# A change to a kernel

A Trainium2 kernel in raw Bass. Each change is traced through the code before it is run; then its result is given, and at the end why.

## The inputs

The reference program's inputs, by name, type and shape:

~~~text
x: float32 [32, 128, 512]
ctx_2048: float32 [32, 128, 512]
mask_BxS2_bk0: bool [32, 128]
L0_attn_wq: float32 [512, 512]
L0_attn_wk: float32 [512, 512]
L0_attn_wv: float32 [512, 512]
L0_attn_wout: float32 [512, 512]
L0_attn_lambda_q1: float32 [64]
L0_attn_lambda_q2: float32 [64]
L0_attn_lambda_k1: float32 [64]
L0_attn_lambda_k2: float32 [64]
L0_attn_subln_weight: float32 [128]
L0_ffn_gate_weight: float32 [128, 512]
L0_ffn_gate_up_proj: float32 [48, 384, 512]
L0_ffn_down_proj: float32 [48, 512, 192]
L0_ffn_old_to_new: int32 [128]
~~~

## The kernel

This version passes the check below. Parts that the changes do not touch are left out, as marked.

~~~python
import math
from contextlib import ExitStack
import numpy as np
import concourse.bass as bass
from concourse import mybir
FP32 = mybir.dt.float32
FP32R = mybir.dt.float32r
BF16 = mybir.dt.bfloat16
I32 = mybir.dt.int32
U8 = mybir.dt.uint8
ALU = mybir.AluOpType
ACT = mybir.ActivationFunctionType
AX = mybir.AxisListType
P = 128
NB = 32
DM = 512
KC = DM // P
NH2 = 8
HALF = 64
NF = HALF // 2
H = NH2 // 2
M = 128
NEXP = 128
E = 48
INTER = 192
CAP = 192
HS = CAP // 2
T = NB * P
EPS = 1e-5
INV_SCALING = float(P) ** 0.5
XSCALE = float(DM) ** -0.5
LAMBDA_INIT = 0.8 - 0.6 * math.exp(-0.3 * 12)
BIG = 1e30
TOKEN = DM + E
ROW = TOKEN + 1
SLOTS = CAP * E
class Batch:
    def __init__(self, pair, off, limit):
        self.pair, self.off, self.limit = pair, off, limit
        self.parity = off % 2
        self.half = pair + off // 2
        self.index = 2 * pair + off
    def exists(self):
        return not isinstance(self.pair, int) or 0 <= self.index < self.limit
    def first(self):
        return isinstance(self.pair, int) and self.index == 0
    def is_(self, n):
        return isinstance(self.pair, int) and self.index == n
    def back(self, n):
        return Batch(self.pair, self.off - n, self.limit)
    def next(self):
        return Batch(self.pair, self.off + 1, self.limit)
class Steps:
    def __init__(self, sem, names):
        self.sem, self.names = sem, names.split()
    def after(self, b, name):
        return len(self.names) * b.index + self.names.index(name) + 1
def moved(b, per_batch):
    return b.half * (16 * per_batch) + 16 * per_batch
def decoder_layer(nc, x, ctx_rows, ctx_t, mask, weights, lambdas, subln, gate, gate_up, down_proj,
                  old_to_new, cos_sin, out):
    records = nc.dram_tensor("slot_records", (SLOTS, ROW), FP32, kind="Internal").ap()
    stack = ExitStack()
    with stack:
        def sb(name, shape, dt=FP32):
            return stack.enter_context(nc.sbuf_tensor(name, shape, dt))
        def sem(name):
            return stack.enter_context(nc.semaphore(name))
# ... lines 69 to 71 left out
        W_Q, W_K, W_V, W_OUT = range(4)
# ... lines 73 to 88 left out
        neg_half = sb("neg_half", [P, H])
        o2n_i = sb("o2n_i", [NEXP, 1], I32)
        o2n_f = sb("o2n_f", [NEXP, 1])
        expert_iota = sb("expert_iota", [P, E])
        is_new = sb("is_new", [NEXP, E])
        absent_bias = sb("absent_bias", [P, E])
        slot_base = sb("slot_base", [P, E])
        token_ids = sb("token_ids", [P, NB], I32)
        x_ln = sb("x_ln", [P, 2, DM])
        qk_both = sb("qk_both", [P, 4 * DM])
        st1 = sb("st1", [P, 6])
        mv1 = sb("mv1", [P, 2])
        rstd1 = sb("rstd1", [P, 1])
        shift1 = sb("shift1", [P, 1])
        xn1 = sb("xn1", [P, 2, DM])
        xn1_high = sb("xn1_high", [P, KC, P], FP32R)
        xn1_low = sb("xn1_low", [P, KC, P], FP32R)
        qk_cos = qk_both[:, 0:2 * DM].rearrange("p (g r f) -> p g r f", r=2, f=NF)
        qk_sin = qk_both[:, 2 * DM:4 * DM].rearrange("p (g r f) -> p g r f", r=2, f=NF)
        qk_rot = sb("qk_rot", [P, 2 * NH2, 2, NF])
        q_t = sb("q_t", [P, H, P])
        k_t = sb("k_t", [P, H, P])
        v_sb = sb("v_sb", [P, 2, DM])
        neg_max = sb("neg_max", [P, 2, H])
        neg_max_s = sb("neg_max_s", [P, 2, H])
        probs = sb("probs", [P, 2, H, P])
        prob_sum = sb("prob_sum", [P, 2, H])
        coef = sb("coef", [P, 2, H])
        weighted = sb("weighted", [P, H, P])
        diff = sb("diff", [P, H, P])
        diff_t = sb("diff_t", [P, H, P])
        squares = sb("squares", [P, H, P])
        sq_sum = sb("sq_sum", [P, H])
        sq_mean = sb("sq_mean", [P, H])
        rstd_h = sb("rstd_h", [P, H])
        heads = sb("heads", [P, H, P])
        heads_t = sb("heads_t", [P, H, P])
        heads_high = sb("heads_high", [P, H, P], FP32R)
        heads_low = sb("heads_low", [P, H, P], FP32R)
        x_res = sb("x_res", [P, 2, DM])
        x1 = sb("x1", [P, 2, DM])
        st2 = sb("st2", [P, 6])
        mv2 = sb("mv2", [P, 2])
        rstd2 = sb("rstd2", [P, 1])
        xn2 = sb("xn2", [P, DM])
        xn2_t = sb("xn2_t", [P, KC, P])
        ctx_sb = sb("ctx_sb", [M, 2, DM])
        ctx_t_sb = sb("ctx_t_sb", [P, 2, KC, M])
        mask_bias = sb("mask_bias", [P, M])
        xscore_kept = sb("xscore_kept", [P, M])
        xscore = sb("xscore", [P, M])
        xneg_max = sb("xneg_max", [P, 1])
        xshifted = sb("xshifted", [P, M])
        xprobs = sb("xprobs", [P, M])
        xsum = sb("xsum", [P, 1])
        xprobs_t = sb("xprobs_t", [M, P])
        xinv = sb("xinv", [P, 1])
        xcoef = sb("xcoef", [P, 1])
        x2 = sb("x2", [P, 2, DM])
        st3 = sb("st3", [P, 6])
        mv3 = sb("mv3", [P, 2])
        rstd3 = sb("rstd3", [P, 1])
        row = sb("row", [P, 2, ROW])
        xn3_t = sb("xn3_t", [P, KC, P])
        logits = sb("logits", [P, E])
        top8 = sb("top8", [P, 8])
        rest = sb("rest", [P, E])
        chosen = sb("chosen", [P, E], BF16)
        lneg_max = sb("lneg_max", [P, 1])
        lexp = sb("lexp", [P, E])
        lexp_chosen = sb("lexp_chosen", [P, E])
        wsum = sb("wsum", [P, 1])
        winv = sb("winv", [P, 1])
        taken = sb("taken", [P, E])
        pos = sb("pos", [P, E])
        fits = sb("fits", [P, E])
        address = sb("address", [P, E])
        key = sb("key", [P, E])
        slot8 = sb("slot8", [P, 8])
        no_slot = sb("no_slot", [P, 8])
        slot_idx = sb("slot_idx", [P, 2, 8], I32)
        gu_sb = sb("gu_sb", [P, 2, KC, 2 * INTER])
        dn_both = sb("dn_both", [P, 2, 2 * DM])
        dn_sb, dn2_sb = dn_both[:, :, 0:DM], dn_both[:, :, DM:2 * DM]
        assert 2 * (INTER - P) == P
        blank = dn_both[0:HS, :, :].rearrange("p e n -> p (e n)")[:, 0:2 * ROW]
        slot_table = sb("slot_table", [HS, E * 2], I32)
        scatter_idx = sb("scatter_idx", [HS, 2, 2], I32)
        rows = w_raw[0:HS, :, :, :].rearrange("p a c n -> p (a c n)")[:, 0:4 * ROW]\
            .rearrange("p (e h n) -> p e h n", e=2, h=2)
        weight_of = [sb("weight_even", [HS, 2]), sb("weight_odd", [HS, 2])]
        def split_buffers(w):
            flat = w[:, :, :, :].rearrange("p m c n -> p (m c n)")
            at = 0
            for parts, *shape in ((P, 2, KC, 2 * INTER), (P, 2, KC, CAP), (P, 2, 1, DM), (P, 2, 1, DM),
                                  (P, 2, 1, CAP), (P, 2, 1, CAP)):
                size = int(np.prod(shape))
                yield flat[0:parts, at:at + size].rearrange("p (e c n) -> p e c n", e=2, c=shape[1])
                at += size
        gu_high, rows_high, dn_high, dn2_high, h1_high, h2_both = split_buffers(w_high)
        gu_low, rows_low, dn_low, dn2_low, h1_low, _ = split_buffers(w_low)
        h2_high, h2_low = h2_both[0:INTER - P], h2_both[INTER - P:P]
        silu1 = sb("silu1", [P, CAP])
        silu2 = sb("silu2", [INTER - P, CAP])
        h1 = sb("h1", [P, CAP])
        h2 = sb("h2", [INTER - P, CAP])
        y = qk_both[0:HS, :].rearrange("p (e h n) -> p e h n", e=2, h=2)
        ps = stack.enter_context(nc.psum_tensor("ps", [P, 8, DM], FP32))
        bank_ta, bank_tb = ps[:, 0, :], ps[:, 1, :]
        banks_qk = ps[:, 2:4, :]
        bank_r = ps[:, 4, :]
        xscore_ps, logit_ps = bank_r[:, 0:M], bank_r[:, M:M + E]
        count_ps = bank_r[:, 2 * M:2 * M + 2 * E]
        bank_o = ps[:, 5, :]
        banks_s = ps[:, 6:8, :]
        bank_v = ps[:, 6, :]
        def blocks(bank):
            return bank.rearrange("p (c n) -> p c n", n=P)
        s_blank = sem("constants_filled")
        s_made = sem("constants_made")
        d_w = [sem(f"weights_loaded{m}") for m in range(4)]
        s_rope = sem("rope_table_loaded")
        s_split_a = sem("weights_high_made")
        s_split_v = sem("weights_low_made")
        s_late = sem("late_weights_loaded")
        once = Batch(0, 0, 1)
        setup_v = Steps(sem("setup_by_vector"), "prod sum old new gap lambda gate absent valid")
        setup_t = Steps(sem("setup_by_tensor"), "gate")
        setup_a = Steps(sem("setup_by_scalar"), "exp")
        s_blank_rec = sem("blank_record_made")
        s_empty = sem("empty_slots_written")
        s_spare = sem("spare_rows_written")
        d_xln = [sem("x_for_norm_loaded0"), sem("x_for_norm_loaded1")]
        d_xres = [sem("x_residual_loaded0"), sem("x_residual_loaded1")]
        d_ctx = [sem("context_loaded0"), sem("context_loaded1")]
        d_x2 = [sem("residual_stored0"), sem("residual_stored1")]
        d_slot = [sem("slots_scattered0"), sem("slots_scattered1")]
        ln1 = Steps(sem("norm1_vector"), "stats aggr eps shift")
        ln1_p = Steps(sem("norm1_pool"), "rstd")
        ln1_a = Steps(sem("norm1_scalar"), "normed")
        prj_t = Steps(sem("project_tensor"), "xT q qk v qT kT")
        prj_a = Steps(sem("project_scalar"), "xT v qT kT")
        prj_v = Steps(sem("project_vector"), "low")
        rope = Steps(sem("rope_vector"), "cos sin real imag_k")
        rope_p = Steps(sem("rope_pool"), "imag_q")
        att_t = Steps(sem("attend_tensor"), "scores diffT pv")
        hds_t = Steps(sem("heads_tensor"), "headsT")
        hds_a = Steps(sem("heads_scalar"), "headsT high")
        att_o = Steps(sem("attend_tensor_project"), "proj")
        att_a = Steps(sem("attend_scalar"), "exp diffT square")
        att_v = Steps(sem("attend_vector"), "max negmax inv coef weighted diff sqmean heads")
        att_l = Steps(sem("attend_vector_low"), "low")
        att_p = Steps(sem("attend_pool"), "rstd")
        crs_v = Steps(sem("cross_vector"), "x1 stats aggr eps normed kept score max shifted")
        crs_b = Steps(sem("cross_vector_bias"), "bias")
        crs_p = Steps(sem("cross_pool"), "rstd")
        crs_t = Steps(sem("cross_tensor"), "xT scores probsT readout")
        crs_a = Steps(sem("cross_scalar"), "xT exp probsT")
        out_v = Steps(sem("readout_vector"), "inv coef x2 stats aggr eps normed")
        out_p = Steps(sem("readout_pool"), "rstd")
        rte_t = Steps(sem("route_tensor"), "xT logits counts")
        rte_a = Steps(sem("route_scalar"), "xT exp")
        rte_v = Steps(sem("route_vector"), "logits top8 rest chosen negmax pos taken")
# ... lines 252 to 267 left out
        dwn_t = Steps(sem("down_tensor"), "y0 y1")
        dwn_i = Steps(sem("down_vector_index"), "index")
        dwn_v = Steps(sem("down_vector"), "y1")
        dwn_a = Steps(sem("down_scalar"), "y0")
        def raw(m):
            if m == 2:
                return gu_sb[:, :, :, :].rearrange("p e c n -> p (e c n)")[:, 0:KC * DM]\
                    .rearrange("p (c n) -> p c n", c=KC)
            return w_raw[:, m % 3, :, :]
        block = stack.enter_context(nc.Block())
        SKEW = {"norm": 0, "project": 1, "attend": 2, "cross": 3, "route": 4, "slots": 5}
        PAIRS, FIRST, LAST = (NB + 6) // 2, 4, NB // 2 - 1
        def turns(eng, turn, after_first=None):
            def trip(pair):
                for j in range(2):
                    turn({k: Batch(pair, j - s, NB) for k, s in SKEW.items()})
                    if after_first and isinstance(pair, int) and 2 * pair + j == 0:
                        after_first()
            for pair in range(FIRST):
                trip(pair)
            with eng.Fori(FIRST, LAST) as pair:
                trip(pair)
            for pair in range(LAST, PAIRS):
                trip(pair)
        ESKEW = {"gather": 0, "turn": 1, "up": 2, "down": 3}
        EPAIRS, EFIRST, ELAST = (E + 4) // 2, 3, E // 2
        def expert_turns(eng, turn):
            def trip(pair):
                for j in range(2):
                    turn({k: Batch(pair, j - s, E) for k, s in ESKEW.items()})
            for pair in range(EFIRST):
                trip(pair)
            with eng.Fori(EFIRST, ELAST) as pair:
                trip(pair)
            for pair in range(ELAST, EPAIRS):
                trip(pair)
        s_paced = {nc.vector.engine: sem("vector_paced"), nc.gpsimd.engine: sem("pool_paced"),
                   nc.scalar.engine: sem("scalar_paced")}
        def settled(eng):
            eng.sem_inc(s_paced[eng.engine], 1)
        @block.sync
        def _(sp):
            def load_first():
                for m in range(3):
                    sp.dma_start(raw(m), weights[m * P:(m + 1) * P, :, :]).then_inc(d_w[m], 16)
                    if m == 0:
                        sp.dma_start(rope_tab[:, :, :], cos_sin).then_inc(s_rope, 16)
                load_x(Batch(0, 1, NB))
            def load_late():
                for n in range(4):
                    sp.dma_start(lam_in[:, n, :], lambdas[n].partition_broadcast(P)).then_inc(s_late, 16)
                sp.dma_start(subln_sb[:, :], subln.rearrange("(p o) -> p o", o=1)).then_inc(s_late, 16)
                sp.dma_start(o2n_i[:, :], old_to_new.rearrange("(p o) -> p o", o=1)).then_inc(s_late, 16)
                sp.dma_start(gate_sb[:, :], gate).then_inc(s_late, 16)
                sp.dma_start(mask_sb[:, :], mask.partition_broadcast(P)).then_inc(s_late, 16)
                sp.wait_ge(s_split_v, 1)
                sp.dma_start(raw(3), weights[3 * P:4 * P, :, :]).then_inc(d_w[3], 16)
            def load_gate_up(e):
                if e.back(2).exists():
                    sp.wait_ge(wgu_v.sem, wgu_v.after(e.back(2), "low"))
                sp.dma_start(gu_sb[:, e.parity, :, :], gate_up[bass.ds(e.index * P, P), :, :])\
                  .then_inc(d_gu[e.parity], 16)
            def load_down(e):
                if e.back(2).exists():
                    sp.wait_ge(wdn_v.sem, wdn_v.after(e.back(2), "low2"))
                sp.dma_start(dn_both[:, e.parity, :], down_proj[bass.ds(e.index * P, P), :])\
                  .then_inc(d_dn[e.parity], 16)
            def load_rows(e):
                if e.back(2).exists():
                    sp.wait_ge(ffn_t.sem, ffn_t.after(e.back(2), "rowsT1"))
                    sp.wait_ge(ffn_w.sem, ffn_w.after(e.back(2), "weight"))
                sp.dma_start(rows[:, e.parity, :, :].rearrange("p h n -> p (h n)"),
                             records[bass.ds(e.index * CAP, CAP), :].rearrange("(p h) n -> p (h n)", h=2))\
                  .then_inc(d_rows[e.parity], 16)
            def load_experts():
                sp.wait_ge(s_split_v, 3)
                sp.wait_ge(s_spare, 16)
                sp.wait_ge(s_empty, 16)
                for off in range(2):
                    load_gate_up(Batch(0, off, E))
                    load_down(Batch(0, off, E))
            def load_x(n):
                if n.back(2).exists():
                    sp.wait_ge(ln1_a.sem, ln1_a.after(n.back(2), "normed"))
                sp.dma_start(x_ln[:, n.parity, :], x[bass.ds(n.index * P, P), :])\
                  .then_inc(d_xln[n.parity], 16)
            def turn(b):
                n, c, r = b["norm"].next(), b["cross"].next(), b["route"]
                if r.exists():
                    sp.wait_ge(out_p.sem, out_p.after(r, "rstd"))
                    sp.dma_start(out[bass.ds(r.index * P, P), :], x2[:, r.parity, :])\
                      .then_inc(d_x2[r.parity], 16)
                if n.exists() and not b["norm"].first():
                    load_x(n)
                if c.exists():
                    if c.back(2).exists():
                        sp.wait_ge(crs_v.sem, crs_v.after(c.back(2), "x1"))
                    sp.dma_start(x_res[:, c.parity, :], x[bass.ds(c.index * P, P), :])\
                      .then_inc(d_xres[c.parity], 16)
                    if c.back(2).exists():
                        sp.wait_ge(crs_t.sem, crs_t.after(c.back(2), "readout"))
                    sp.dma_start(ctx_t_sb[:, c.parity, :, :], ctx_t[bass.ds(c.index * P, P), :, :])\
                      .then_inc(d_ctx[c.parity], 16)
                    sp.dma_start(ctx_sb[:, c.parity, :], ctx_rows[bass.ds(c.index * M, M), :])\
                      .then_inc(d_ctx[c.parity], 16)
                if b["project"].first():
                    load_late()
                if b["slots"].is_(2):
                    load_experts()
            load_x(Batch(0, 0, NB))
            turns(sp, turn, load_first)
            for par in range(2):
                sp.wait_ge(d_slot[par], 16 * 8 * NB // 2)
            load_rows(Batch(0, 0, E))
            load_rows(Batch(0, 1, E))
            load_gate_up(Batch(1, 0, E))
            with sp.Fori(1, E // 2 - 1) as pair:
                for off in range(2):
                    load_gate_up(Batch(pair, off + 1, E))
                    load_rows(Batch(pair, off, E))
                    load_down(Batch(pair, off, E))
            load_gate_up(Batch(E // 2 - 1, 1, E))
            for off in range(2):
                load_rows(Batch(E // 2 - 1, off, E))
                load_down(Batch(E // 2 - 1, off, E))
            for par in range(2):
                sp.wait_ge(d_add[par], 16 * 2 * E // 2)
        @block.gpsimd
        def _(pool):
            pool.memset(ident[:, :], 0.0).then_inc(s_blank, 1)
            pool.memset(ones[:, :], 1.0)
            pool.memset(before_bf[:, :], 1.0).then_inc(s_blank, 1)
            pool.memset(neg_half[:, :], -0.5)
            pool.memset(blank, 0.0).then_inc(s_blank, 1)
            pool.iota(token_ids[:, :], [[P, NB]], base=0, channel_multiplier=1)
            pool.iota(expert_iota[:, :], [[1, E]], base=0, channel_multiplier=0,
                      allow_small_or_imprecise_dtypes=True)
            pool.iota(slot_base[:, :], [[CAP, E]], base=1, channel_multiplier=0,
                      allow_small_or_imprecise_dtypes=True)
            pool.memset(ones_bf[:, :], 1.0)
            pool.wait_ge(s_blank, 3)
            pool.iota(blank.rearrange("p (h n) -> p h n", h=2)[:, :, TOKEN:ROW].bitcast(I32), [[1, 2], [1, 1]], base=T,
                      channel_multiplier=2).then_inc(s_blank_rec, 1)
            pool.affine_select(out=ident[:, :], in_=ident[:, :], compare_op=ALU.not_equal, fill=1.0, base=0,
                               pattern=[[-1, P]], channel_multiplier=1)
            pool.affine_select(out=before_bf[:, :], in_=before_bf[:, :], compare_op=ALU.is_gt, fill=0.0,
                               base=0, pattern=[[1, P]], channel_multiplier=-1).then_inc(s_made, 1)
            pool.wait_ge(s_made, 1)
            pool.wait_ge(s_blank_rec, 1)
            pool.dma_start(out[T:T + CAP, :].rearrange("(p h) n -> p h n", h=2),
                           blank.rearrange("p (h n) -> p h n", h=2)[:, :, 0:DM]).then_inc(s_spare, 16)
            def turn(b):
                n, p, a, c, o, s = (b[k] for k in ("norm", "project", "attend", "cross", "route", "slots"))
                def scatter(k0):
                    for k in range(k0, k0 + 2):
                        pool.indirect_dma_start(
                            out=records,
                            out_offset=bass.IndirectOffsetOnAxis(ap=slot_idx[:, s.parity, k:k + 1], axis=0),
                            in_=row[:, s.parity, :], in_offset=None,
                            bounds_check=SLOTS - 1, oob_is_err=False).then_inc(d_slot[s.parity], 16)
                for steps, ready, b_, rstd, mv in ((out_p, out_v, o, rstd3, mv3), (ln1_p, ln1, n, rstd1, mv1),
                                                   (crs_p, crs_v, c, rstd2, mv2)):
                    if b_.exists():
                        pool.wait_ge(ready.sem, ready.after(b_, "eps"))
                        pool.tensor_tensor(rstd[:, :], mv[:, 1:2], neg_half[:, 0:1], ALU.pow).then_inc(steps.sem, 1)
                if s.first():
                    pool.wait_ge(s_empty, 16)
                if s.exists():
                    pool.wait_ge(slt_v.sem, slt_v.after(s, "token"))
                    settled(pool)
                    scatter(0)
                    scatter(2)
                if p.exists():
                    pool.wait_ge(rope.sem, rope.after(p, "sin"))
                    if p.back(1).exists():
                        pool.wait_ge(prj_t.sem, prj_t.after(p.back(1), "kT"))
                    pool.tensor_tensor(qk_rot[:, 0:NH2, 1, :], qk_cos[:, 0:NH2, 1, :], qk_sin[:, 0:NH2, 0, :],
                                       ALU.add).then_inc(rope_p.sem, 1)
                if a.exists():
                    pool.wait_ge(att_v.sem, att_v.after(a, "sqmean"))
                    pool.tensor_tensor(rstd_h[:, :], sq_mean[:, :], neg_half[:, :], ALU.pow)\
                        .then_inc(att_p.sem, 1)
                if s.exists():
                    scatter(4)
                    scatter(6)
            turns(pool, turn)
            def expert_turn(b):
                d = b["down"]
                if d.exists():
                    if d.back(1).exists():
                        pool.wait_ge(d_add[d.back(1).parity], moved(d.back(1), 2))
                    pool.wait_ge(dwn_a.sem, dwn_a.after(d, "y0"))
                    pool.wait_ge(dwn_v.sem, dwn_v.after(d, "y1"))
                    pool.wait_ge(dwn_i.sem, dwn_i.after(d, "index"))
                    settled(pool)
                    for h in range(2):
                        pool.indirect_dma_start(
                            out=out, out_offset=bass.IndirectOffsetOnAxis(ap=scatter_idx[:, d.parity, h:h + 1], axis=0),
                            in_=y[:, d.parity, h, :], in_offset=None,
                            bounds_check=T + CAP - 1, oob_is_err=True,
                            compute_op=ALU.add).then_inc(d_add[d.parity], 16)
            for par in range(2):
                pool.wait_ge(d_x2[par], 16 * NB // 2)
            expert_turns(pool, expert_turn)
        @block.scalar
        def _(act):
            def copy(dst, src, steps, scale=None):
                if scale is None:
                    act.activation(dst, src, ACT.Copy).then_inc(steps.sem, 1)
                else:
                    act.activation(dst, src, ACT.Copy, scale=scale).then_inc(steps.sem, 1)
            def split(m):
                act.wait_ge(d_w[m], 16)
                act.activation(w_high[:, m, :, :], raw(m), ACT.Copy).then_inc(s_split_a, 1)
            def turn(b):
                n, p, a, c, r = (b[k] for k in ("norm", "project", "attend", "cross", "route"))
                if p.exists():
                    act.wait_ge(prj_t.sem, prj_t.after(p, "xT"))
                    if p.back(1).exists():
                        act.wait_ge(prj_t.sem, prj_t.after(p.back(1), "v"))
                        act.wait_ge(prj_v.sem, prj_v.after(p.back(1), "low"))
                    copy(xn1_high[:, :, :], blocks(bank_ta), prj_a)
                if p.first():
                    split(1)
                    split(2)
                    act.wait_ge(s_blank_rec, 1)
                    act.dma_start(records.rearrange("(e p h) n -> p e (h n)", p=HS, h=2),
                                  blank.unsqueeze(1).to_broadcast([HS, E, 2 * ROW])).then_inc(s_empty, 16)
                if c.exists():
                    act.wait_ge(hds_t.sem, hds_t.after(c, "headsT"))
                    if c.back(1).exists():
                        act.wait_ge(att_l.sem, att_l.after(c.back(1), "low"))
                    copy(heads_t[:, :, :], blocks(bank_tb), hds_a, scale=subln_sb[:, :])
                    act.wait_ge(hds_a.sem, hds_a.after(c, "headsT"))
                    if c.back(1).exists():
                        act.wait_ge(att_o.sem, att_o.after(c.back(1), "proj"))
                    copy(heads_high[:, :, :], heads_t[:, :, :], hds_a)
                if a.exists():
                    act.wait_ge(att_v.sem, att_v.after(a, "negmax"))
                    if a.back(1).exists():
                        act.wait_ge(att_v.sem, att_v.after(a.back(1), "diff"))
                    for s in range(2):
                        for h in range(H):
                            last = act.activation(probs[:, s, h, :], blocks(banks_s[:, s, :])[:, h, :], ACT.Exp,
                                                  bias=neg_max_s[:, s, h:h + 1], scale=INV_SCALING,
                                                  accum_out=prob_sum[:, s, h:h + 1])
                    last.then_inc(att_a.sem, 1)
                if r.exists():
                    act.wait_ge(rte_t.sem, rte_t.after(r, "xT"))
                    copy(xn3_t[:, :, :], blocks(bank_tb), rte_a)
                if n.exists():
                    act.wait_ge(ln1.sem, ln1.after(n, "shift"))
                    if n.back(2).exists():
                        act.wait_ge(prj_t.sem, prj_t.after(n.back(2), "xT"))
                    act.activation(xn1[:, n.parity, :], x_ln[:, n.parity, :], ACT.Identity, bias=shift1[:, :],
                                   scale=rstd1[:, :]).then_inc(ln1_a.sem, 1)
                if c.exists():
                    act.wait_ge(crs_t.sem, crs_t.after(c, "xT"))
                    copy(xn2_t[:, :, :], blocks(bank_ta), crs_a)
                if a.exists():
                    act.wait_ge(att_t.sem, att_t.after(a, "diffT"))
                    copy(diff_t[:, :, :], blocks(bank_tb), att_a)
                if c.exists():
                    act.wait_ge(crs_v.sem, crs_v.after(c, "shifted"))
                    if c.back(1).exists():
                        act.wait_ge(out_v.sem, out_v.after(c.back(1), "inv"))
                    act.activation(xprobs[:, :], xshifted[:, :], ACT.Exp, scale=XSCALE,
                                   accum_out=xsum[:, :]).then_inc(crs_a.sem, 1)
                if a.exists():
                    act.wait_ge(att_t.sem, att_t.after(a, "pv"))
                    if a.back(1).exists():
                        act.wait_ge(att_v.sem, att_v.after(a.back(1), "sqmean"))
                    for h in range(H):
                        last = act.activation(squares[:, h, :], blocks(bank_o)[:, h, :], ACT.Square,
                                              accum_out=sq_sum[:, h:h + 1])
                    last.then_inc(att_a.sem, 1)
                if c.exists():
                    act.wait_ge(crs_t.sem, crs_t.after(c, "probsT"))
                    copy(xprobs_t[:, :], bank_ta[:, 0:P], crs_a)
                if p.exists():
                    act.wait_ge(prj_t.sem, prj_t.after(p, "v"))
                    if p.back(2).exists():
                        act.wait_ge(att_t.sem, att_t.after(p.back(2), "pv"))
                    copy(v_sb[:, p.parity, :], bank_v, prj_a)
                if p.exists():
                    act.wait_ge(prj_t.sem, prj_t.after(p, "qT"))
                    if p.back(1).exists():
                        act.wait_ge(att_t.sem, att_t.after(p.back(1), "scores"))
                    copy(q_t[:, :, :], blocks(bank_tb), prj_a)
                    act.wait_ge(prj_t.sem, prj_t.after(p, "kT"))
                    copy(k_t[:, :, :], blocks(bank_ta), prj_a)
                if r.exists():
                    act.wait_ge(rte_v.sem, rte_v.after(r, "negmax"))
                    if r.back(1).exists():
                        act.wait_ge(slt_v.sem, slt_v.after(r.back(1), "wsum"))
                    act.activation(lexp[:, :], logits[:, :], ACT.Exp, bias=lneg_max[:, :])\
                        .then_inc(rte_a.sem, 1)
                if p.first():
                    act.wait_ge(s_late, 16 * 8)
                    act.wait_ge(setup_v.sem, setup_v.after(once, "sum"))
                    act.activation(lam_exp[:, :], lam_sum[:, :], ACT.Exp).then_inc(setup_a.sem, 1)
                if a.first():
                    split(3)
            split(0)
            turns(act, turn)
            def expert_turn(b):
# ... lines 574 to 579 left out
                if u.exists():
                    act.wait_ge(gup_t.sem, gup_t.after(u, "first"))
                    if u.back(1).exists():
                        act.wait_ge(gup_v.sem, gup_v.after(u.back(1), "h2"))
                    act.activation(silu1[:, :], ps[:, 2, 0:CAP], ACT.Silu).then_inc(gup_a.sem, 1)
                    act.wait_ge(gup_t.sem, gup_t.after(u, "second"))
                    act.activation(silu2[:, :], ps[0:INTER - P, 3, 0:CAP], ACT.Silu).then_inc(gup_a.sem, 1)
                if t.exists():
                    for h in range(2):
                        act.wait_ge(ffn_t.sem, ffn_t.after(t, f"rowsT{h}"))
                        if t.back(2).exists():
                            act.wait_ge(gup_t.sem, gup_t.after(t.back(2), "second"))
                        copy(rows_high[:, t.parity, :, h * HS:(h + 1) * HS],
                             ps[:, h, 0:KC * HS].rearrange("p (c n) -> p c n", c=KC), ffn_a)
                if u.exists():
                    if u.back(2).exists():
# ... lines 596 to 599 left out
                if d.exists():
                    act.wait_ge(dwn_t.sem, dwn_t.after(d, "y0"))
                    act.wait_ge(ffn_w.sem, ffn_w.after(d, "weight"))
                    if d.back(2).exists():
                        act.wait_ge(d_add[d.back(2).parity], moved(d.back(2), 2))
                    copy(y[:, d.parity, 0, :], ps[0:HS, 4, :], dwn_a, scale=weight_of[d.parity][:, 0:1])
                if u.exists():
                    act.wait_ge(d_dn[u.parity], moved(u, 1))
# ... lines 608 to 613 left out
        def _(dve):
            def split(m):
                dve.wait_ge(s_split_a, m + 1)
                dve.tensor_tensor(w_low[:, m, :, :], raw(m), w_high[:, m, :, :].bitcast(FP32), ALU.subtract)\
                    .then_inc(s_split_v, 1)
# ... lines 619 to 635 left out
            def setup_router():
                dve.memset(taken[:, :], 0.0)
                dve.wait_ge(setup_t.sem, setup_t.after(once, "gate"))
                dve.tensor_copy(gate_new[:, :, :], ps[:, 7, 0:KC * E]
                                .rearrange("p (c e) -> p c e", c=KC)).then_inc(setup_v.sem, 1)
                dve.tensor_scalar(absent_bias[:, :], ps[:, 7, KC * E:(KC + 1) * E], -1.0, BIG,
                                  ALU.add, ALU.mult).then_inc(setup_v.sem, 1)
                dve.reduce_max(valid[:, :], mask_sb[:, :].rearrange("p (b m) -> p b m", m=M), AX.X)\
                    .then_inc(setup_v.sem, 1)
                dve.wait_ge(setup_v.sem, setup_v.after(once, "valid"))
            def turn(b):
# ... lines 647 to 658 left out
                if s.exists():
                    dve.wait_ge(slt_v.sem, slt_v.after(s, "wsum"))
                    dve.reciprocal(winv[:, :], wsum[:, :]).then_inc(slt_v.sem, 1)
                    dve.scalar_tensor_tensor(fits[:, :], pos[:, :], float(CAP), chosen[:, :],
                                             ALU.is_lt, ALU.mult).then_inc(slt_v.sem, 1)
                if r.exists():
# ... lines 665 to 670 left out
                if s.exists():
                    dve.wait_ge(slt_v.sem, slt_v.after(s, "winv"))
                    dve.tensor_scalar(row[:, s.parity, DM:TOKEN], lexp_chosen[:, :], winv[:, :], None,
                                      ALU.mult).then_inc(slt_v.sem, 1)
                    dve.tensor_tensor(address[:, :], pos[:, :], slot_base[:, :], ALU.add).then_inc(slt_v.sem, 1)
# ... lines 676 to 767 left out
                if s.exists():
                    dve.tensor_scalar_add(row[:, s.parity, TOKEN:ROW].bitcast(I32),
                                          token_ids[:, bass.ds(s.index, 1)], 0.0).then_inc(slt_v.sem, 1)
                if c.exists():
# ... lines 772 to 774 left out
                if a.exists():
                    dve.wait_ge(att_v.sem, att_v.after(a, "coef"))
                    dve.tensor_tensor(weighted[:, :, :], probs[:, 1, :, :],
                                      coef[:, 1, :].unsqueeze(2).to_broadcast([P, H, P]), ALU.mult)\
                                          .then_inc(att_v.sem, 1)
                if c.exists():
# ... lines 781 to 796 left out
                def rotary(buf, i):
                    qk = banks_qk.rearrange("p a (g f) -> p (a g) f", f=NF)
                    dve.tensor_tensor(
                        buf[:, :, :, :].rearrange("p g r f -> p (g r) f"), qk,
                        rope_tab[:, i:i + 1, :].to_broadcast([P, 4 * NH2, NF]), ALU.mult).then_inc(rope.sem, 1)
                if p.first():
                    dve.wait_ge(s_rope, 16)
# ... lines 804 to 863 left out
                if a.exists():
# ... lines 865 to 867 left out
                    dve.tensor_tensor(heads[:, :, :], blocks(bank_o),
                                      rstd_h[:, :].unsqueeze(2).to_broadcast([P, H, P]), ALU.mult)\
                                          .then_inc(att_v.sem, 1)
                if p.first():
# ... lines 872 to 877 left out
            def left_by(dst, src, high):
                return dve.tensor_tensor(dst, src, high.bitcast(FP32), ALU.subtract)
            def expert_turn(b):
# ... lines 881 to 893 left out
                if u.exists():
                    dve.wait_ge(gup_a.sem, gup_a.after(u, "silu1"))
                    if u.back(1).exists():
                        dve.wait_ge(gup_v.sem, gup_v.after(u.back(1), "low2"))
                    dve.tensor_tensor(h1[:, :], silu1[:, :], ps[:, 2, CAP:2 * CAP], ALU.mult).then_inc(gup_v.sem, 1)
                    dve.wait_ge(gup_a.sem, gup_a.after(u, "silu2"))
                    dve.tensor_tensor(h2[:, :], silu2[:, :], ps[INTER - P:P, 3, 0:CAP], ALU.mult)\
                        .then_inc(gup_v.sem, 1)
                if t.exists():
                    for h in range(2):
                        dve.wait_ge(ffn_a.sem, ffn_a.after(t, f"high{h}"))
                        if t.back(2).exists():
                            dve.wait_ge(gup_t.sem, gup_t.after(t.back(2), "second"))
                        half = slice(h * HS, (h + 1) * HS)
                        left_by(rows_low[:, t.parity, :, half],
                                ps[:, h, 0:KC * HS].rearrange("p (c n) -> p c n", c=KC),
                                rows_high[:, t.parity, :, half]).then_inc(ffn_v.sem, 1)
                if u.exists():
# ... lines 912 to 917 left out
                if d.exists():
                    dve.wait_ge(dwn_t.sem, dwn_t.after(d, "y1"))
                    dve.wait_ge(ffn_w.sem, ffn_w.after(d, "weight"))
                    dve.tensor_scalar(y[:, d.parity, 1, :], ps[0:HS, 5, :], weight_of[d.parity][:, 1:2],
                                      None, ALU.mult).then_inc(dwn_v.sem, 1)
                if u.exists():
# ... lines 924 to 929 left out
                if t.exists():
                    dve.wait_ge(d_rows[t.parity], moved(t, 1))
                    dve.tensor_copy(slot_table[:, bass.ds(2 * t.index, 2)],
                                    rows[:, t.parity, :, TOKEN:ROW].bitcast(I32).rearrange("p h o -> p (h o)"))\
                        .then_inc(ffn_w.sem, 1)
                    if t.back(2).exists():
# ... lines 936 to 943 left out
        def _(pe):
            def gate_columns():
                pe.wait_ge(setup_v.sem, setup_v.after(once, "new"))
                for c in range(KC):
                    pe.matmul(ps[:, 7, c * E:(c + 1) * E], gate_sb[:, c * P:(c + 1) * P], is_new[:, :],
                              start=True, stop=True)
                pe.matmul(ps[:, 7, KC * E:(KC + 1) * E], ones[:, :], is_new[:, :],
                          start=True, stop=True).then_inc(setup_t.sem, 1)
            def transpose4(bank, src):
                for c in range(KC):
                    last = pe.transpose(blocks(bank)[:, c, :], src(c), ident[:, :])
                return last
            def product(dst, left, right, n=KC):
                for c in range(n):
                    last = pe.matmul(dst, left(c), right(c), start=(c == 0), stop=(c == n - 1))
                return last
            def product_r(dst, high, low, m, first):
                if first:
                    pe.wait_ge(s_split_v, m + 1)
                parts = [(high, w_high), (high, w_low), (low, w_high)]
                for n, (left, right) in enumerate(parts):
                    for c in range(KC):
                        last = pe.matmul(dst, left[:, c, :], right[:, m, c, :], start=(n == 0 and c == 0),
                                         stop=(n == 2 and c == KC - 1))
                    yield last
            def turn(b):
# ... lines 970 to 1086 left out
            def expert_turn(b):
                t, u, d = b["turn"], b["up"], b["down"]
                if u.exists():
# ... lines 1090 to 1093 left out
                    def gate_up_block(dst, m):
                        cols = slice(m * P, (m + 1) * P)
                        pairs = [(gu_high, rows_high), (gu_high, rows_low), (gu_low, rows_high)]
                        for n, (left, right) in enumerate(pairs):
                            for k in range(KC):
                                last = pe.matmul(dst, left[:, u.parity, k, cols], right[:, u.parity, k, :],
                                                 start=(n == 0 and k == 0), stop=(n == 2 and k == KC - 1))
                        return last
                    for m in range(2):
                        last = gate_up_block(ps[:, 2, m * CAP:(m + 1) * CAP], m)
                    last.then_inc(gup_t.sem, 1)
                    gate_up_block(ps[:, 3, 0:CAP], 2).then_inc(gup_t.sem, 1)
                if t.exists():
                    pe.wait_ge(d_rows[t.parity], moved(t, 1))
                    for h in range(2):
                        if t.back(1).exists():
                            pe.wait_ge(ffn_v.sem, ffn_v.after(t.back(1), f"low{h}"))
                        for c in range(KC):
                            last = pe.transpose(ps[:, h, c * HS:(c + 1) * HS], rows[:, t.parity, h, c * P:(c + 1) * P],
                                                ident[0:HS, 0:HS])
                        last.then_inc(ffn_t.sem, 1)
                if d.exists():
                    pe.wait_ge(wdn_v.sem, wdn_v.after(d, "low2"))
                    pe.wait_ge(gup_v.sem, gup_v.after(d, "low2"))
                    for h in range(2):
# ... lines 1119 to 1121 left out
                        else:
                            if d.back(1).exists():
                                pe.wait_ge(dwn_v.sem, dwn_v.after(d.back(1), "y1"))
                        half = slice(h * HS, (h + 1) * HS)
                        dst = ps[0:HS, 4 + h, :]
                        pairs = [(h1_high, dn_high, P), (h1_high, dn_low, P), (h1_low, dn_high, P),
                                 (h2_both, dn2_high, P), (h2_both, dn2_low, P)]
# ... lines 1129 to 1133 left out
def kernel(x, ctx_2048, mask_BxS2_bk0, L0_attn_wq, L0_attn_wk, L0_attn_wv, L0_attn_wout, L0_attn_lambda_q1,
# ... lines 1135 to 1139 left out
    def chunked(w):
        return w.T.reshape(w.shape[1] // P, P, w.shape[0]).transpose(1, 0, 2)
    def halves(w):
        return w.reshape(NH2, NF, 2, DM).transpose(0, 2, 1, 3).reshape(DM, DM)
    wq, wk = halves(f(L0_attn_wq)), halves(f(L0_attn_wk))
    gu = f(L0_ffn_gate_up_proj)
    g, u = gu[:, :INTER], gu[:, INTER:]
    gu = np.concatenate([g[:, :P], u[:, :P], g[:, P:], u[:, P:]], axis=1)
    dn = f(L0_ffn_down_proj).transpose(0, 2, 1)
    dn = np.concatenate([dn[:, :P], np.concatenate([dn[:, P:], dn[:, P:]], axis=1)], axis=2)
    gu = gu.transpose(0, 2, 1).reshape(E, KC, P, 2 * INTER).transpose(0, 2, 1, 3).reshape(E * P, KC, 2 * INTER)
    ctx = f(ctx_2048)
    angle = np.outer(np.arange(P), 1.0 / 10000.0 ** (np.arange(0, HALF, 2).astype(np.float64) / HALF))
# ... lines 1153 to 1171 left out
    ap = {k: nc.dram_tensor(f"in_{k}", v.shape, mybir.dt.from_np(v.dtype), kind="ExternalInput").ap()
          for k, v in arrays.items()}
    out = nc.dram_tensor("layer_out", (T + CAP, DM), FP32, kind="ExternalOutput").ap()
# ... lines 1175 to 1179 left out
~~~

## The check

Each version is built for the chip and then run in the instruction-level simulator with its race detector on. The run must end, and the outputs must be finite and agree with the reference within bounds. A version can fail by a data race, a semaphore race, a deadlock, NaN or inf, wrong values, a read of memory that it has not written, or a refusal by the build. The simulator fills memory that was never written with NaN and refuses most reads of bytes that still belong to an earlier tile.

## Change 1, to the kernel above

~~~diff
--- before.py
+++ after.py
@@ -170,8 +170,8 @@
         gu_sb = sb("gu_sb", [P, 2, KC, 2 * INTER])
         dn_both = sb("dn_both", [P, 2, 2 * DM])
         dn_sb, dn2_sb = dn_both[:, :, 0:DM], dn_both[:, :, DM:2 * DM]
-        assert 2 * (INTER - P) == P
-        blank = dn_both[0:HS, :, :].rearrange("p e n -> p (e n)")[:, 0:2 * ROW]
+        assert 2 * (INTER - P) == P and 3 * P == 2 * CAP
+        blank = dn_both[:, :, :].rearrange("p e n -> p (e n)")[:, 0:3 * ROW].rearrange("p (q n) -> p q n", q=3)
         slot_table = sb("slot_table", [HS, E * 2], I32)
         scatter_idx = sb("scatter_idx", [HS, 2, 2], I32)
         rows = w_raw[0:HS, :, :, :].rearrange("p a c n -> p (a c n)")[:, 0:4 * ROW]\
@@ -342,7 +342,7 @@
             def load_experts():
                 sp.wait_ge(s_split_v, 3)
                 sp.wait_ge(s_spare, 16)
-                sp.wait_ge(s_empty, 16)
+                sp.wait_ge(s_empty, 16 * 3)
                 for off in range(2):
                     load_gate_up(Batch(0, off, E))
                     load_down(Batch(0, off, E))
@@ -406,16 +406,20 @@
                       allow_small_or_imprecise_dtypes=True)
             pool.memset(ones_bf[:, :], 1.0)
             pool.wait_ge(s_blank, 3)
-            pool.iota(blank.rearrange("p (h n) -> p h n", h=2)[:, :, TOKEN:ROW].bitcast(I32), [[1, 2], [1, 1]], base=T,
-                      channel_multiplier=2).then_inc(s_blank_rec, 1)
+            spare = blank[:, :, TOKEN:ROW].bitcast(I32)
+            pool.iota(spare[:, 0, :], [[1, 1]], base=T, channel_multiplier=1).then_inc(s_blank_rec, 1)
+            pool.iota(spare[:, 1, :], [[1, 1]], base=T + P - CAP, channel_multiplier=1).then_inc(s_blank_rec, 1)
+            pool.iota(spare[:, 2, :], [[1, 1]], base=T + CAP - P, channel_multiplier=1).then_inc(s_blank_rec, 1)
+            pool.wait_ge(s_blank_rec, 3)
+            pool.iota(spare[0:CAP - P, 1, :], [[1, 1]], base=T + P, channel_multiplier=1).then_inc(s_blank_rec, 1)
             pool.affine_select(out=ident[:, :], in_=ident[:, :], compare_op=ALU.not_equal, fill=1.0, base=0,
                                pattern=[[-1, P]], channel_multiplier=1)
             pool.affine_select(out=before_bf[:, :], in_=before_bf[:, :], compare_op=ALU.is_gt, fill=0.0,
                                base=0, pattern=[[1, P]], channel_multiplier=-1).then_inc(s_made, 1)
             pool.wait_ge(s_made, 1)
-            pool.wait_ge(s_blank_rec, 1)
+            pool.wait_ge(s_blank_rec, 4)
             pool.dma_start(out[T:T + CAP, :].rearrange("(p h) n -> p h n", h=2),
-                           blank.rearrange("p (h n) -> p h n", h=2)[:, :, 0:DM]).then_inc(s_spare, 16)
+                           blank[0:HS, 0:2, 0:DM]).then_inc(s_spare, 16)
             def turn(b):
                 n, p, a, c, o, s = (b[k] for k in ("norm", "project", "attend", "cross", "route", "slots"))
                 def scatter(k0):
@@ -431,7 +435,7 @@
                         pool.wait_ge(ready.sem, ready.after(b_, "eps"))
                         pool.tensor_tensor(rstd[:, :], mv[:, 1:2], neg_half[:, 0:1], ALU.pow).then_inc(steps.sem, 1)
                 if s.first():
-                    pool.wait_ge(s_empty, 16)
+                    pool.wait_ge(s_empty, 16 * 3)
                 if s.exists():
                     pool.wait_ge(slt_v.sem, slt_v.after(s, "token"))
                     settled(pool)
@@ -490,9 +494,11 @@
                 if p.first():
                     split(1)
                     split(2)
-                    act.wait_ge(s_blank_rec, 1)
-                    act.dma_start(records.rearrange("(e p h) n -> p e (h n)", p=HS, h=2),
-                                  blank.unsqueeze(1).to_broadcast([HS, E, 2 * ROW])).then_inc(s_empty, 16)
+                    act.wait_ge(s_blank_rec, 4)
+                    for q in range(3):
+                        act.dma_start(records.rearrange("(j q p) n -> p q j n", q=3, p=P)[:, q, :, :],
+                                      blank[:, q:q + 1, :].to_broadcast([P, SLOTS // (3 * P), ROW]))\
+                          .then_inc(s_empty, 16)
                 if c.exists():
                     act.wait_ge(hds_t.sem, hds_t.after(c, "headsT"))
                     if c.back(1).exists():
~~~

### Trace

1. Hunks in order.
 - `blank`: from `[96, 1122]` to `[128, 3, 561]` over `dn_both`, with a wider assert.
 - `load_experts`: the wait on `s_empty` goes from 16 to 48.
 - Pool setup: one iota becomes four, `s_blank_rec` counts to 4, and the spare-row DMA source is `blank[0:HS, 0:2, 0:DM]`.
 - Pool `s.first()`: the `s_empty` wait becomes 48.
 - Scalar `p.first()`: waits for `s_blank_rec` 4, then issues three DMAs into `records`, each adding 16 to `s_empty`.

2. Shape of `blank`. `dn_both` is `[128, 2, 1024]`, so the flattened row has 2048 floats, and 3 * 561 = 1683 fits. The assert holds: 2 * 64 = 128, and 3 * 128 = 384 = 2 * 192. No allocation is added, so space is unchanged.

3. Does anything else own the larger footprint, partitions 96 to 127 and columns 1122 to 1682? The printed aliases of `dn_both` are `dn_sb`, `dn2_sb` and `blank`. `raw(m)` uses `w_raw` and `gu_sb`; `rows` uses `w_raw`. The first printed overwrite is `load_down` in `load_experts`, behind `s_spare` and `s_empty`. The left-out setup lines of Vector cannot be inspected. The declarations left out at 73 to 88 stand before `dn_both` and cannot alias it.

4. Memset against iotas. Pool issues `pool.memset(blank, 0.0).then_inc(s_blank, 1)` as the third increment and then `pool.wait_ge(s_blank, 3)`. Exactly three printed increments exist (`ident`, `before_bf`, `blank`), so 3 means that the memset of all 128 partitions has completed. The later iotas write over settled zeros.

5. Iotas against each other. `spare` is `[128, 3, 1]` in int32, a 4-byte to 4-byte bitcast. The first three write `spare[:, 0, :]`, `spare[:, 1, :]` and `spare[:, 2, :]`, which are distinct words, so they need no order. The fourth writes `spare[0:64, 1, :]`, overlapping the second. Could a Q7 core let the fourth land first? `pool.wait_ge(s_blank_rec, 3)` stands between, and only the first three have been able to increment by then. The overlap is ordered.
 Each output is `[parts, 1]` with the pattern `[[1, 1]]`, one element per partition. All start at partition 0. GpSimd touches only SBUF here.

6. Values of the spare index. Formerly record e*192 + 2p + h held T + 2p + h, that is T plus (row mod 192). The new layout gives row = 384j + 128q + p.
 - q = 0: p in 0..127 needs T + p; base T gives it.
 - q = 1, p < 64: row mod 192 = 128 + p; the fourth iota gives T + 128 + p.
 - q = 1, p >= 64: 128 + p - 192 = p - 64; base T + 128 - 192 = T - 64 gives T at p = 64 and T + 63 at p = 127.
 - q = 2: 256 + p - 192 = 64 + p; base T + 64 gives up to T + 191.
 All 384 residues agree with the former table. The temporary values T - 64 to T - 1 of the second iota sit on partitions 0 to 63 and are replaced before any reader, by the wait for 4. The scatter bound `T + CAP - 1` is kept, and indices inside one add DMA remain distinct.

7. Spare-row DMA. The destination is `[96, 2, 512]` from rows T to T + 191; the source `blank[0:96, 0:2, 0:512]` is the same shape. Column 560, the index, lies outside 0:512, so zeros are written to all 192 rows. The wait for 4 precedes it, and the memset finished before that.

8. Records DMAs. 9216 / 384 = 24, so `records.rearrange("(j q p) n -> p q j n", ...)[:, q, :, :]` is `[128, 24, 561]`. `SLOTS // (3 * P)` is 24, and `blank[:, q:q + 1, :]` of `[128, 1, 561]` broadcasts to match. First trip q = 0: rows 384j + 0..127. Middle q = 1: rows 384j + 128..255. Last q = 2: rows 384j + 256..383, ending at 23*384 + 383 = 9215. The union is every row exactly once, so no two of the three DMAs overlap in DRAM and no destination element is named twice. The source repeats, which the Trainium skill's DMA page allows. The SBUF side takes its partitions from dim 0; later dims step 0 and 1. Descriptors: 128 * 24 / 16 = 192 per engine, far below 65,535. No cast is involved, so the Scalar queue is legal.

9. Question: can some engine pass `s_empty` early? Three DMAs in flight share one semaphore, and intermediate counts prove nothing. Both printed waits ask for 16 * 3 = 48, the full total, so every DMA must have landed. No printed wait for 16 on `s_empty` remains. On Pool it precedes the first scatter into `records`; on Sync it precedes the first `load_down`.

10. `s_blank_rec`: the total of increments is 4, and Pool's last wait and Scalar's wait both ask for 4. Pool's inner wait for 3 comes before the fourth instruction is issued, so no other increment can meet it. `s_spare` still gets one DMA and 16.

11. Progress. Pool's setup waits depend on Pool alone. Scalar waits for 4 at the first project turn, behind `split(1)` and `split(2)`, which wait for weight loads as before. Sync reaches `load_experts` at slots batch 2, and Pool waits for 48 at slots batch 0. Scalar issues the three DMAs at project batch 0 with no dependence on either. No cycle appears.

12. Later readers of `records`: `load_rows` runs after `d_slot[par]` reaches 16 * 8 * 16 for both parities. Those scatters follow Pool's wait for 48, which orders the blank writes before both the scatters and the loads. Empty slots then read zero data, zero weights and the index checked in step 6.

13. Neighbours and names. The affine selects on `ident` and `before_bf` keep `s_blank` 3 before them. `spare` is bound before its uses. In Scalar's `turn`, `q` hides none of the batch names `n, p, a, c, r`.

14. Weighing. No fault is found in the printed lines. The riskiest new access is the overwrite of `spare[0:CAP - P, 1, :]`, closed by `pool.wait_ge(s_blank_rec, 3)`, followed by the broadcast reads, closed by `act.wait_ge(s_blank_rec, 4)`. Reuse of `dn_both` is closed by `sp.wait_ge(s_empty, 16 * 3)`. What remains open is an unseen use of the wider footprint. The forecast is a pass.

Verdict before the run: it passes the check (chance of passing: 93 in 100).

### Result

The version passed the check.

## Why change 1 passed

A near version failed with a data race:

~~~text
RaceCondition: Serialization hazard (Pool instruction with Q7 core 4 writing SBUF partitions 64-79 then Pool instruction with Q7 core 0 writing SBUF partitions 64-79): the earlier instruction is Pool instruction #15 and engine Pool is only synchronized with Pool instructions through #9 when the current instruction issues; two Q7 cores both reading, or both writing, the same 16 SBUF partitions at the same time can corrupt data and hang the Pool engine (seen on trn2 hardware). Make the Pool engine wait for the earlier instruction's completion before it issues the current one.
Earlier instruction:
[cut]
~~~

From that version to this one:

~~~diff
--- before.py
+++ after.py
@@ -409,7 +409,8 @@
             spare = blank[:, :, TOKEN:ROW].bitcast(I32)
             pool.iota(spare[:, 0, :], [[1, 1]], base=T, channel_multiplier=1).then_inc(s_blank_rec, 1)
+            pool.iota(spare[:, 1, :], [[1, 1]], base=T + P - CAP, channel_multiplier=1).then_inc(s_blank_rec, 1)
+            pool.iota(spare[:, 2, :], [[1, 1]], base=T + CAP - P, channel_multiplier=1).then_inc(s_blank_rec, 1)
+            pool.wait_ge(s_blank_rec, 3)
             pool.iota(spare[0:CAP - P, 1, :], [[1, 1]], base=T + P, channel_multiplier=1).then_inc(s_blank_rec, 1)
-            pool.iota(spare[CAP - P:P, 1, :], [[1, 1]], base=T, channel_multiplier=1).then_inc(s_blank_rec, 1)
-            pool.iota(spare[:, 2, :], [[1, 1]], base=T + CAP - P, channel_multiplier=1).then_inc(s_blank_rec, 1)
             pool.affine_select(out=ident[:, :], in_=ident[:, :], compare_op=ALU.not_equal, fill=1.0, base=0,
                                pattern=[[-1, P]], channel_multiplier=1)
~~~

The easiest place to break is the Pool setup, where `blank` now needs its middle column filled in two halves. In this version every iota starts at partition 0: three cover all 128 partitions, and the last covers `spare[0:CAP - P, 1, :]`, partitions 0 to 63. Core 4 therefore owns partitions 64-79 in each full iota, and no other core writes them. The deciding line is `pool.iota(spare[:, 1, :], [[1, 1]], base=T + P - CAP, channel_multiplier=1)`, which fills the upper half from a full-width start: at partition 64 it gives T - 64 + 64 = T.

The near version filled that half with `spare[CAP - P:P, 1, :]`. Its operand starts at partition 64, so core 0 serves 64-79. The message names core 4 writing them, then core 0. The earlier instruction is likely the full iota on `spare[:, 0, :]`, with no wait between. The words written differ; the hazard is two cores on the same 16 partitions. That rule comes from the message.

The price is an overlap: the second iota leaves T - 64 to T - 1 on partitions 0 to 63. The fourth replaces them after `pool.wait_ge(s_blank_rec, 3)`, and both readers of `blank` wait for 4; only the Scalar DMAs read the index column.

The trace in hindsight. The forecast was right. Step 5 decided it, but only in part. It recorded "All start at partition 0" and used the wait for 3 to close the overlap in bytes; it never asked which Q7 core serves which partitions, the hazard of the near version. Step 14 accordingly names the overwrite and its wait, not the partition starts. Step 6's index table holds when recounted for all three columns, as do step 8's 24 groups and last row 9215, and the totals 48 and 4. One inference is false: step 5 says that the first three iotas write distinct words, "so they need no order". The near version's iotas also wrote distinct words and raced; these three need no order because each starts at partition 0, so that every 16-partition group keeps its core. Step 3 left open an unseen use of the wider footprint; the pass settles that for the simulator. A run on a chip is not run.

To carry over. When a Pool fill is split by partition range, count the Q7 cores from each operand's start partition and check that unwaited Pool instructions give every 16-partition group to the same core, even where the written words are disjoint.
